# A change to a kernel

A Trainium2 kernel in Tile. Each change is traced through the code before it is run; then its result is given, and at the end why.

## The inputs

From the reference program:

~~~python
kernel_name = 'mk_adj_preln_d2_adj_64_8a1050'
~~~

The reference program's inputs, by name, type and shape:

~~~text
x: float32 [4096, 64]
adj: float32 [4096, 4096]
L0_gnn_weight: float32 [64, 64]
L0_gnn_bias: float32 [64]
L1_gnn_weight: float32 [64, 64]
L1_gnn_bias: float32 [64]
~~~

## The kernel

This version passes the check below. Parts that the changes do not touch are left out, as marked.

~~~python
import math
from contextlib import ExitStack
import numpy as np
import concourse.bass as bass
import concourse.tile as tile
from concourse import mybir
from concourse.masks import make_identity, make_lower_triangular
from concourse._compat import with_exitstack
F32 = mybir.dt.float32
BF16 = mybir.dt.bfloat16
F8 = mybir.dt.float8e4
AF = mybir.ActivationFunctionType
ALU = mybir.AluOpType
AX = mybir.AxisListType
PSUM = bass.MemoryType.PSUM
P = 128
LN_EPS = 1e-5
MIN_NORM = 1e-15
DEG_MIN = 1e-8
MAX_NEIGH = 100.0
CLIP2 = 2.0 * math.atanh(float(np.float32(1.0 - 1e-5)))
HALF_CLIP2 = float(np.float32(CLIP2 / 2.0))
CLIP2 = 2.0 * HALF_CLIP2
U_MIN = 2e-4
U_SLOPE = 2.0 * (2.0 / 3.0 - 8.0 / 15.0 * U_MIN)
Y_MIN = 2.0 ** -24
B_MIN = 1e-7
LN_SHIFT = 34
# ... lines 29 to 36 stand in the diff
    adj: bass.AP,
    w0: bass.AP,
    b0: bass.AP,
    w1: bass.AP,
    b1: bass.AP,
    out: bass.AP,
):
    nc = tc.nc
    N, D = x.shape
    NB = N // P
    SB = 4
    SW = SB * P
    NS = NB // SB
    DA = D + 2
    x_v = x.rearrange("(b p) c -> p b c", p=P)
    out_v = out.rearrange("(b p) c -> p b c", p=P)
    const = ctx.enter_context(tc.tile_pool(name="const", bufs=1))
    maskp = ctx.enter_context(tc.tile_pool(name="mask", bufs=1))
    vp = ctx.enter_context(tc.tile_pool(name="vp", bufs=1, space=bass.MemoryType.DRAM))
    nc.scalar.preload_act_table_set("natural_log_exp_and_others")
    ident = const.tile([P, P], F32, name="ident")
    make_identity(nc, ident)
    ones = const.tile([P, P], F32, name="ones")
    nc.vector.memset(ones, 1.0)
    shp_c = const.tile([P, 1], F32, name="shp_c")
    nc.vector.memset(shp_c, 0.5 * LN_SHIFT * LN2)
    shm_c = const.tile([P, 1], F32, name="shm_c")
    nc.vector.memset(shm_c, -0.5 * LN_SHIFT * LN2)
    low_c = const.tile([P, 1], F32, name="low_c")
    nc.vector.memset(low_c, U_SLOPE * U_MIN)
    one_deg = const.tile([P, D + 3], BF16, name="one_deg")
    nc.vector.memset(one_deg, 0.0)
    nc.vector.memset(one_deg[:, D + 2 : D + 3], 1.0)
    ident_b = const.tile([P, P], BF16, name="ident_b")
    nc.vector.tensor_copy(ident_b, ident)
    w0_sb = const.tile([D, D], F32, name="w0_sb")
    nc.scalar.dma_start(out=w0_sb, in_=w0)
    w1_sb = const.tile([D, D], F32, name="w1_sb")
    nc.scalar.dma_start(out=w1_sb, in_=w1)
    b0_sb = const.tile([P, D], F32, name="b0_sb")
    nc.scalar.dma_start(out=b0_sb, in_=b0.partition_broadcast(P))
    b1_sb = const.tile([P, D], F32, name="b1_sb")
    nc.scalar.dma_start(out=b1_sb, in_=b1.partition_broadcast(P))
    def cols(t, n=D):
        return t.unsqueeze(2).to_broadcast([t.shape[0], t.shape[1], n])
    def layernorm_relu(pool, xin, h, sq):
        mean = pool.tile([P, NB], F32, name="ln_mean")
        ve = pool.tile([P, NB], F32, name="ln_ve")
        r = pool.tile([P, NB], F32, name="ln_r")
        t = pool.tile([P, NB], F32, name="ln_t")
        nc.vector.tensor_reduce(mean, xin, AX.X, ALU.add)
        nc.vector.tensor_scalar(mean, mean, 1.0 / D, None, ALU.mult)
        nc.vector.tensor_tensor(h, xin, cols(mean), ALU.subtract)
        nc.scalar.activation(sq, h, AF.Square)
        nc.vector.tensor_reduce(ve, sq, AX.X, ALU.add)
        nc.vector.tensor_scalar(ve, ve, 1.0 / D, LN_EPS, ALU.mult, ALU.add)
        nc.scalar.activation(r, ve, AF.Ln)
        nc.scalar.activation(r, r, AF.Exp, scale=-0.5)
        nc.vector.tensor_tensor(t, r, r, ALU.mult)
        nc.vector.tensor_tensor(t, t, ve, ALU.mult)
        nc.vector.tensor_scalar(t, t, -0.5, 1.5, ALU.mult, ALU.add)
        nc.vector.tensor_tensor(r, r, t, ALU.mult)
        nc.vector.scalar_tensor_tensor(h, h, 0.0, cols(r), ALU.max, ALU.mult)
    masks = [maskp.tile([P, NB, SW], F8, name=f"mask{s}") for s in range(NS)]
    v_dram = vp.tile([N, D], F32, name="v_dram")
    with ExitStack() as l0:
        keep = l0.enter_context(tc.tile_pool(name="keep", bufs=1))
        hb = keep.tile([P, NB, DA + 1], F32, name="hb")
        lhs = keep.tile([DA, N], F32, name="lhs")
        bv = keep.tile([P, NB], F32, name="bv")
        ab = keep.tile([P, NB], F32, name="ab")
        rb = keep.tile([P, NB], F32, name="rb")
        sg = keep.tile([P, NB], F32, name="sg")
        nsg = keep.tile([P, NB], F32, name="nsg")
        kap = keep.tile([P, NB], F32, name="kap")
        with tc.tile_pool(name="prep", bufs=1) as prep, tc.tile_pool(
            name="prep_ps", bufs=2, space=PSUM
        ) as pps:
            xin = prep.tile([P, NB, D], F32, name="xin")
            nc.sync.dma_start(out=xin, in_=x_v)
            h = prep.tile([P, NB, D], F32, name="h")
            sq = prep.tile([P, NB, D], F32, name="sq")
            x2 = prep.tile([P, NB], F32, name="x2")
# ... lines 120 to 136 left out
                tp = pps.tile([P, SW], F32, name="tp")
# ... lines 138 to 140 left out
        adjp = l0.enter_context(tc.tile_pool(name="adjp", bufs=4))
# ... lines 142 to 145 left out
        fin = l0.enter_context(tc.tile_pool(name="fin", bufs=1))
        ps_u = l0.enter_context(tc.tile_pool(name="ps_u", bufs=2, space=PSUM))
        ps_a = l0.enter_context(tc.tile_pool(name="ps_a", bufs=2, space=PSUM))
        ps_g = l0.enter_context(tc.tile_pool(name="ps_g", bufs=2, space=PSUM))
        ps_m = l0.enter_context(tc.tile_pool(name="ps_m", bufs=2, space=PSUM))
# ... lines 151 to 156 left out
            tp = ps_m.tile([P, SW], F32, name="mi")
# ... lines 158 to 161 left out
            sp = ps_m.tile([P, SW], F32, name="mi")
# ... lines 163 to 174 left out
        def load(s, j):
            a_sb = adjp.tile([P, SB, P], F32, name="a_sb")
            nc.sync.dma_start(
                out=a_sb,
                in_=adj[bass.ts(s, SW), bass.ts(j, P)].rearrange("(b p) f -> p b f", p=P),
            )
            return a_sb
# ... lines 182 to 211 left out
        def transpose(t):
            a_ps = ps_a.tile([P, SW], BF16, name="a_ps")
            upper = t["a"].bitcast(BF16)
            for k in range(SB):
                nc.tensor.transpose(a_ps[:, bass.ts(k, P)], upper[:, k, 1 : 2 * P : 2], ident_b)
            nc.scalar.activation(masks[t["s"]][:, t["j"], :], a_ps, AF.Copy, saturate=False)
        def aggregate(t):
            s, j, r = t["s"], t["j"], t["r"]
            at = masks[s][:, j, :]
            g = t["gr"]["g"][0 : DA + 1, :]
            nc.tensor.matmul(g, lhsT=one_deg, rhs=at, start=(j == 0), stop=False)
            nc.vector.tensor_tensor(r, at, r, ALU.mult)
            nc.tensor.matmul(g, lhsT=hb[:, j, :], rhs=r, start=False, stop=(j == NB - 1))
        def finish(s, gr):
            bs = bass.ts(s, SB)
            gs = fin.tile([DA + 1, SW], F32, name="gs")
            nc.scalar.copy(gs, gr["g"][0 : DA + 1, :])
            gp = ps_m.tile([P, SW], F32, name="mi")
# ... lines 230 to 234 left out
            kd = fin.tile([P, SB], F32, name="kd")
# ... lines 236 to 256 left out
            tp = ps_m.tile([P, SW], F32, name="mi")
            for k in range(SB):
                nc.tensor.transpose(tp[0:D, bass.ts(k, P)], tmp[:, k, :], ident)
            at = fin.tile([DA + 1, SW], F32, name="gs")
            nc.scalar.copy(at[0:D, :], tp[0:D, :])
            tr = ps_m.tile([P, SW], F32, name="mi")
# ... lines 263 to 277 left out
        tiles = [(s, j) for s in range(NS) for j in range(NB)]
        live = {}
# ... lines 280 to 302 left out
    l1 = ctx.enter_context(tc.tile_pool(name="l1", bufs=1))
    x1 = l1.tile([P, NB, D], F32, name="x1")
    sup = l1.tile([P, NB, 2 * D], BF16, name="sup")
    sup3 = l1.tile([P, NB, D], BF16, name="sup3")
    tri_f = l1.tile([P, P], F32, name="tri_f")
    make_lower_triangular(nc, tri_f, val=1.0, diag=False)
    nc.vector.scalar_tensor_tensor(tri_f, ident, -BIG, tri_f, ALU.mult, ALU.add)
    before = l1.tile([P, P], BF16, name="before")
    nc.vector.tensor_copy(before, tri_f)
    rest = l1.tile([P, P], BF16, name="rest")
    nc.vector.tensor_scalar(rest, tri_f, -1.0, 1.0, ALU.mult, ALU.add)
    w_c = l1.tile([P, 1], F32, name="w_c")
    nc.vector.memset(w_c, -(BIG + W_SHIFT) * LN2)
    pair = l1.tile([P, D], F32, name="pair")
    nc.vector.tensor_tensor(pair, ident[:, 0:D], ident[:, D : 2 * D], ALU.add)
    rows = l1.tile([P, NB], mybir.dt.int32, name="rows")
    nc.gpsimd.iota(rows, pattern=[[P, NB]], base=0, channel_multiplier=1)
    with tc.tile_pool(name="mid", bufs=1) as mid, tc.tile_pool(name="mid2", bufs=2) as mid2, tc.tile_pool(
        name="mid_ps", bufs=2, space=PSUM
    ) as mps:
        nc.sync.dma_start(out=x1, in_=x_v)
        h = mid.tile([P, NB, D], F32, name="h1")
        sq = mid.tile([P, NB, D], F32, name="sq1")
        vn = mid.tile([P, NB], F32, name="vn")
        th = mid.tile([P, NB], F32, name="th")
# ... lines 328 to 345 left out
        for g in range(NS):
# ... lines 347 to 350 left out
            ht = mid2.tile([D, SW], F32, name="ht")
# ... lines 352 to 357 left out
            res = mid2.tile([P, SB, D], F32, name="res")
            nc.vector.tensor_copy(res, sp)
            parts = [sup[:, bs, 0:D], sup[:, bs, D : 2 * D], sup3[:, bs, :]]
            for n, part in enumerate(parts):
                nc.vector.tensor_copy(part, res)
                if n < 2:
                    nc.vector.tensor_tensor(res, res, part, ALU.subtract)
        nc.vector.tensor_tensor(x1, x1, b1_sb.unsqueeze(1).to_broadcast([P, NB, D]), ALU.add)
    wk = ctx.enter_context(tc.tile_pool(name="wk", bufs=8))
    fk = ctx.enter_context(tc.tile_pool(name="fk", bufs=2))
    def write(s, o_ps, pool):
        bs = bass.ts(s, SB)
        ot = fk.tile([P, SW], F32, name="ot")
        nc.scalar.mul(ot, o_ps, 2.0**W_SHIFT)
        rp = pool.tile([P, SW], F32, name=f"t{s % 4}")
        rpv = rp[:, 0 : SB * D].rearrange("p (k c) -> p k c", k=SB)
        for k in range(SB):
            nc.tensor.matmul(
                rpv[:, k, :], lhsT=ot[:, bass.ts(k, P)], rhs=pair, start=True, stop=True
            )
        o_sb = fk.tile([P, SB, D], F32, name="o_sb")
        nc.vector.tensor_tensor(o_sb, rpv, x1[:, bs, :], ALU.add)
        nc.sync.dma_start(out=out_v[:, bs, :], in_=o_sb)
    for half in range(2):
        with tc.tile_pool(name=f"ps_t{half}", bufs=1, space=PSUM) as ps_t, tc.tile_pool(
            name=f"ps_o{half}", bufs=1, space=PSUM
        ) as ps_o:
            groups = range(half * 4, half * 4 + 4)
            t_ps = {s: ps_t.tile([P, SW], F32, name=f"t{s % 4}") for s in groups}
            o_ps = {s: ps_o.tile([P, SW], F32, name=f"o{s % 4}") for s in groups}
            def gather(j, ws):
                for s, w in ws.items():
                    nc.tensor.matmul(
                        o_ps[s], lhsT=sup[:, j, :], rhs=w, start=(j == NB - 1), stop=(j == 0)
                    )
                for s, w in ws.items():
                    nc.tensor.matmul(
                        o_ps[s][0:D, :],
                        lhsT=sup3[:, j, :],
                        rhs=w,
                        start=False,
                        stop=(j == 0),
                        skip_group_check=True,
                    )
            with tc.manual_schedule():
                prev = None
                for j in reversed(range(NB)):
                    for s in groups:
                        nc.tensor.matmul(
                            t_ps[s],
                            lhsT=before,
                            rhs=masks[s][:, j, :],
                            start=(j == NB - 1),
                            stop=True,
                            skip_group_check=True,
                        )
                    if prev is not None:
                        gather(*prev)
                    ws = {}
                    for s in groups:
                        ws[s] = wk.tile([P, SW], BF16, name="w")
                        nc.scalar.activation(ws[s], t_ps[s], AF.Exp, bias=w_c, scale=-LN2)
                    if j:
                        for s in groups:
                            nc.tensor.matmul(
                                t_ps[s],
                                lhsT=rest,
                                rhs=masks[s][:, j, :],
                                start=False,
                                stop=False,
                                skip_group_check=True,
                            )
                    prev = (j, ws)
# ... lines 431 to 436 stand in the diff
    from concourse.bass_utils import run_bass_kernel_spmd as _run
    nc = _bacc.Bacc("TRN2", target_bir_lowering=False, num_devices=1)
    arrays, args = {}, []
    for name in _INS:
        a = np.ascontiguousarray(inputs[name])
        arrays[f"in_{name}"] = a
        args.append(
            nc.dram_tensor(f"in_{name}", a.shape, mybir.dt.from_np(a.dtype), kind="ExternalInput").ap()
        )
    args.append(nc.dram_tensor("out_0", (4096, 64), F32, kind="ExternalOutput").ap())
    with tile.TileContext(nc) as tc:
        kernel_body(tc, *args)
    r = _run(nc, [arrays], core_ids=[0])
    return r.results[0]["out_0"]
~~~

## The check

Each version is built for the chip and then run in the instruction-level simulator with its race detector on. The run must end, and the outputs must be finite and agree with the reference within bounds. A version can fail by a data race, a semaphore race, a deadlock, NaN or inf, wrong values, a read of memory that it has not written, or a refusal by the build. The simulator fills memory that was never written with NaN and refuses most reads of bytes that still belong to an earlier tile. Tile gives a tile its slot at its first write; tiles of one tag take their slots in the order in which the code first writes them, while other ready work may be reordered; a deadlock over slots is found when the kernel is built.

## Change 1, to the kernel above

~~~diff
--- before.py
+++ after.py
@@ -29,8 +29,17 @@
 LN2 = math.log(2.0)
 BIG = 128.0
 W_SHIFT = 26
+I32 = mybir.dt.int32
+QR = 1024
+CHUNK = 256
+CAND = 24
+MORE = 8
+MAIN = 64
+LIST = 104
+TAIL = LIST - MAIN
+REST = 64
 @with_exitstack
-def kernel_body(
+def dense_path(
     ctx: ExitStack,
     tc: tile.TileContext,
     x: bass.AP,
@@ -431,6 +440,699 @@
                 gather(*prev)
             for s in groups:
                 write(s, o_ps[s], ps_t)
+@with_exitstack
+def kernel_body(
+    ctx: ExitStack,
+    tc: tile.TileContext,
+    x: bass.AP,
+    adj: bass.AP,
+    w0: bass.AP,
+    b0: bass.AP,
+    w1: bass.AP,
+    b1: bass.AP,
+    out: bass.AP,
+):
+    nc = tc.nc
+    N, D = x.shape
+    NB = N // P
+    SB = 4
+    SW = SB * P
+    NS = NB // SB
+    NQ = N // QR
+    QB = QR // P
+    NG = P // 16
+    BL = NG + 1
+    DT = D + 1
+    HALF = N // 2
+    UC = 512
+    UT = HALF // UC
+    x_v = x.rearrange("(b p) c -> p b c", p=P)
+    out_v = out.rearrange("(b p) c -> p b c", p=P)
+    dram = ctx.enter_context(tc.tile_pool(name="dram", bufs=1, space=bass.MemoryType.DRAM))
+    tab_d = dram.tile([N, DT], F32, name="tab_d")
+    z_d = dram.tile([N, D], F32, name="z_d")
+    x1_d = dram.tile([N, D], F32, name="x1_d")
+    sup_d = dram.tile([N, 3 * D], BF16, name="sup_d")
+    tail_d = [dram.tile([P, 2, TAIL // 2], F32, name=f"tail_d{q}") for q in range(NQ)]
+    flag_d = dram.tile([1, 1], I32, name="flag_d")
+    def by_rows(t):
+        return t.rearrange("(b p) c -> p b c", p=P)
+    with ExitStack() as fast:
+        const = fast.enter_context(tc.tile_pool(name="const", bufs=1))
+        maskp = fast.enter_context(tc.tile_pool(name="mask", bufs=1))
+        nc.scalar.preload_act_table_set("natural_log_exp_and_others")
+        ident = const.tile([P, P], F32, name="ident")
+        make_identity(nc, ident)
+        ident_b = const.tile([P, P], BF16, name="ident_b")
+        nc.vector.tensor_copy(ident_b, ident)
+        shp_c = const.tile([P, 1], F32, name="shp_c")
+        nc.vector.memset(shp_c, 0.5 * LN_SHIFT * LN2)
+        shm_c = const.tile([P, 1], F32, name="shm_c")
+        nc.vector.memset(shm_c, -0.5 * LN_SHIFT * LN2)
+        b0_sb = const.tile([P, D], F32, name="b0_sb")
+        nc.scalar.dma_start(out=b0_sb, in_=b0.partition_broadcast(P))
+        b1_sb = const.tile([P, D], F32, name="b1_sb")
+        nc.scalar.dma_start(out=b1_sb, in_=b1.partition_broadcast(P))
+        w1_sb = const.tile([D, D], F32, name="w1_sb")
+        nc.scalar.dma_start(out=w1_sb, in_=w1)
+        w0_sb = const.tile([D + 2, DT], F32, name="w0_sb")
+        nc.vector.memset(w0_sb, 0.0)
+        nc.scalar.dma_start(out=w0_sb[0:D, 0:D], in_=w0)
+        nc.vector.tensor_copy(w0_sb[D : D + 2, D : D + 1], ident[D : D + 2, D : D + 1])
+        e_deg = ident[0 : D + 2, D + 1 : D + 2]
+        part_i = const.tile([P, 1], I32, name="part_i")
+        nc.gpsimd.iota(part_i, pattern=[[0, 1]], base=0, channel_multiplier=1)
+        grp_i = const.tile([P, 1], I32, name="grp_i")
+        nc.vector.tensor_scalar(grp_i, part_i, 4, None, ALU.logical_shift_right)
+        grp = const.tile([P, 1], F32, name="grp")
+        nc.vector.tensor_copy(grp, grp_i)
+        col8_i = const.tile([P, NG], I32, name="col8_i")
+        nc.gpsimd.iota(col8_i, pattern=[[1, NG]], base=0, channel_multiplier=0)
+        gm = const.tile([P, NG], F32, name="gm")
+        nc.vector.tensor_scalar(gm, col8_i, grp, None, ALU.is_equal)
+        pw_i = const.tile([P, 1], I32, name="pw_i")
+        nc.vector.tensor_scalar(pw_i, part_i, 15, None, ALU.bitwise_and)
+        nc.vector.tensor_scalar(pw_i, pw_i, 135, None, ALU.add)
+        nc.vector.tensor_scalar(pw_i, pw_i, 23, None, ALU.logical_shift_left)
+        OFF = P - NG
+        pk = const.tile([P, 2 * OFF + NG], BF16, name="pk")
+        nc.vector.memset(pk, 0.0)
+        nc.vector.tensor_scalar(pk[:, OFF : OFF + NG], gm, pw_i.bitcast(F32), None, ALU.mult)
+        gmb = const.tile([P, NG], BF16, name="gmb")
+        nc.vector.tensor_copy(gmb, gm)
+        jl_i = const.tile([1, UC], I32, name="jl_i")
+        nc.gpsimd.iota(jl_i, pattern=[[0, UC // CHUNK], [1, CHUNK]], base=0, channel_multiplier=0)
+        jl = const.tile([1, UC], BF16, name="jl")
+        nc.vector.tensor_copy(jl, jl_i)
+        ones_r = const.tile([1, P], BF16, name="ones_r")
+        nc.vector.memset(ones_r, 1.0)
+        ones_c = const.tile([P, 1], F32, name="ones_c")
+        nc.vector.memset(ones_c, 1.0)
+        NCH = HALF // CHUNK
+        choff_i = const.tile([P, NCH], I32, name="choff_i")
+        nc.gpsimd.iota(choff_i, pattern=[[CHUNK, NCH]], base=0, channel_multiplier=0)
+        choff = const.tile([P, NCH], F32, name="choff")
+        nc.vector.tensor_copy(choff, choff_i)
+        cg_i = const.tile([P, 1], I32, name="cg_i")
+        nc.vector.tensor_scalar(
+            cg_i, part_i, NG - 1, 16, ALU.bitwise_and, ALU.logical_shift_left
+        )
+        c_i = const.tile([P, 1], I32, name="c_i")
+        nc.vector.tensor_scalar(
+            c_i, part_i, 6, 19, ALU.logical_shift_right, ALU.logical_shift_left
+        )
+        cg = const.tile([P, 1], F32, name="cg")
+        nc.vector.tensor_tensor(cg, cg_i, c_i, ALU.add)
+        half_i = const.tile([P, 1], I32, name="half_i")
+        nc.vector.tensor_scalar(
+            half_i, part_i, 6, 11, ALU.logical_shift_right, ALU.logical_shift_left
+        )
+        half = const.tile([P, 1], F32, name="half")
+        nc.vector.tensor_copy(half, half_i)
+        row16_i = const.tile([P, 16], I32, name="row16_i")
+        nc.gpsimd.iota(row16_i, pattern=[[1, 16]], base=1, channel_multiplier=0)
+        row16 = const.tile([P, 16], F32, name="row16")
+        nc.vector.tensor_copy(row16, row16_i)
+        row128_i = const.tile([P, P], I32, name="row128_i")
+        nc.gpsimd.iota(row128_i, pattern=[[32, NG], [1, 16]], base=1, channel_multiplier=0)
+        row128 = const.tile([P, P], F32, name="row128")
+        nc.vector.tensor_copy(row128, row128_i)
+        full = const.tile([P, NQ, 6], F32, name="full")
+        nc.vector.memset(full, 0.0)
+        def cols(t, n=D):
+            return t.unsqueeze(2).to_broadcast([t.shape[0], t.shape[1], n])
+        def layernorm_relu(pool, xin, h, sq):
+            nb = xin.shape[1]
+            mean = pool.tile([P, nb], F32, name="ln_mean")
+            ve = pool.tile([P, nb], F32, name="ln_ve")
+            r = pool.tile([P, nb], F32, name="ln_r")
+            t = pool.tile([P, nb], F32, name="ln_t")
+            nc.vector.tensor_reduce(mean, xin, AX.X, ALU.add)
+            nc.vector.tensor_scalar(mean, mean, 1.0 / D, None, ALU.mult)
+            nc.vector.tensor_tensor(h, xin, cols(mean), ALU.subtract)
+            nc.scalar.activation(sq, h, AF.Square)
+            nc.vector.tensor_reduce(ve, sq, AX.X, ALU.add)
+            nc.vector.tensor_scalar(ve, ve, 1.0 / D, LN_EPS, ALU.mult, ALU.add)
+            nc.scalar.activation(r, ve, AF.Ln)
+            nc.scalar.activation(r, r, AF.Exp, scale=-0.5)
+            nc.vector.tensor_tensor(t, r, r, ALU.mult)
+            nc.vector.tensor_tensor(t, t, ve, ALU.mult)
+            nc.vector.tensor_scalar(t, t, -0.5, 1.5, ALU.mult, ALU.add)
+            nc.vector.tensor_tensor(r, r, t, ALU.mult)
+            nc.vector.scalar_tensor_tensor(h, h, 0.0, cols(r), ALU.max, ALU.mult)
+        masks = [maskp.tile([P, NB, SW], F8, name=f"mask{s}") for s in range(NS)]
+        with ExitStack() as l0:
+            keep = l0.enter_context(tc.tile_pool(name="keep", bufs=1))
+            hp = keep.tile([P, NB, 3, DT], BF16, name="hp")
+            bv = keep.tile([P, NB], F32, name="bv")
+            kap = keep.tile([P, NB], F32, name="kap")
+            adjp = l0.enter_context(tc.tile_pool(name="adjp", bufs=6))
+            ps_k = l0.enter_context(tc.tile_pool(name="ps_k", bufs=2, space=PSUM))
+            ps_a = l0.enter_context(tc.tile_pool(name="ps_a", bufs=2, space=PSUM))
+            ps_s = l0.enter_context(tc.tile_pool(name="ps_s", bufs=1, space=PSUM))
+            ps_m = l0.enter_context(tc.tile_pool(name="ps_m", bufs=2, space=PSUM))
+            lst = l0.enter_context(tc.tile_pool(name="lst", bufs=1))
+            with tc.tile_pool(name="prep", bufs=1) as prep, tc.tile_pool(name="prep2", bufs=1) as prep2:
+                xin = prep.tile([P, NB, D], F32, name="xin")
+                nc.sync.dma_start(out=xin, in_=x_v)
+                tab = prep.tile([P, NB, DT], F32, name="tab")
+                sq = prep.tile([P, NB, D], F32, name="sq")
+                x2 = prep.tile([P, NB], F32, name="x2")
+                ab = prep.tile([P, NB], F32, name="ab")
+                sg = prep.tile([P, NB], F32, name="sg")
+                h = tab[:, :, 1:DT]
+                layernorm_relu(prep, xin, h, sq)
+                nc.scalar.activation(sq, h, AF.Square)
+                nc.vector.tensor_reduce(x2, sq, AX.X, ALU.add)
+                nc.vector.tensor_scalar(bv, x2, -1.0, 1.0, ALU.mult, ALU.add)
+                nc.vector.tensor_scalar(ab, bv, -1.0, None, ALU.mult)
+                nc.vector.scalar_tensor_tensor(ab, bv, B_MIN, ab, ALU.max, ALU.max)
+                nc.vector.reciprocal(ab, ab)
+                nc.vector.tensor_scalar(kap, bv, MIN_NORM, 0.5, ALU.max, ALU.mult)
+                nc.vector.tensor_tensor(kap, kap, ab, ALU.mult)
+                nc.vector.tensor_scalar(sg, bv, 0.0, 2.0, ALU.is_ge, ALU.mult)
+                nc.vector.scalar_tensor_tensor(
+                    tab[:, :, 0:1], sg.unsqueeze(2), -1.0, ab.unsqueeze(2), ALU.add, ALU.mult
+                )
+                nc.sync.dma_start(out=by_rows(tab_d), in_=tab)
+                for g in range(NS):
+                    tp = ps_m.tile([P, SW], F32, name="mi")
+                    for k in range(SB):
+                        nc.tensor.transpose(tp[0:D, bass.ts(k, P)], h[:, g * SB + k, :], ident)
+                    ht = prep2.tile([D, SW], F32, name="ht")
+                    nc.scalar.copy(ht, tp[0:D, :])
+                    zp = ps_m.tile([P, SB, D], F32, name="mi")
+                    for k in range(SB):
+                        nc.tensor.matmul(
+                            zp[:, k, :], lhsT=ht[:, bass.ts(k, P)], rhs=w0_sb[0:D, 0:D],
+                            start=True, stop=True,
+                        )
+                    nc.scalar.copy(sq[:, bass.ts(g, SB), :], zp)
+                nc.sync.dma_start(out=by_rows(z_d), in_=sq)
+                for n in range(3):
+                    nc.vector.tensor_copy(hp[:, :, n, :], tab)
+                    if n < 2:
+                        nc.vector.tensor_tensor(tab, tab, hp[:, :, n, :], ALU.subtract)
+            gp = l0.enter_context(tc.tile_pool(name="gp", bufs=3))
+            blk = l0.enter_context(tc.tile_pool(name="blk", bufs=1))
+            blk2 = l0.enter_context(tc.tile_pool(name="blk2", bufs=2))
+            mid = l0.enter_context(tc.tile_pool(name="mid", bufs=1))
+            dts = []
+            for n in range(2):
+                t = blk.tile([P, BL, D + 2], F32, name=f"dt{n}")
+                nc.vector.memset(t[:, :, D + 1 : D + 2], 1.0)
+                dts.append(t)
+            quarters = {}
+            def load(q, n):
+                ct, part = divmod(n, 2)
+                if part == 0:
+                    key = ps_k.tile([P, UC], F32, name="key")
+                    nc.tensor.matmul(key, lhsT=ones_r, rhs=jl, start=True, stop=False)
+                    quarters[q]["key"] = key
+                key = quarters[q]["key"]
+                for c in range(2):
+                    for pair in range(2):
+                        a_ps = ps_a.tile([P, SB, 2, P], BF16, name="a_ps")
+                        for k2 in range(2):
+                            rb = part * 4 + pair * 2 + k2
+                            a_sb = adjp.tile([P, UC], F32, name="a_sb")
+                            lo = c * HALF + ct * UC
+                            nc.sync.dma_start(
+                                out=a_sb, in_=adj[bass.ts(q * QB + rb, P), lo : lo + UC]
+                            )
+                            upper = a_sb.bitcast(BF16)[:, 1 : 2 * UC : 2]
+                            at = OFF - c * 64 - rb * NG
+                            nc.tensor.matmul(
+                                key, lhsT=pk[:, at : at + P], rhs=upper, start=False,
+                                stop=(part == 1 and c == 1 and pair == 1 and k2 == 1),
+                            )
+                            for k in range(SB):
+                                nc.tensor.transpose(
+                                    a_ps[:, k, k2, :], upper[:, bass.ts(k, P)], ident_b
+                                )
+                        rb = q * QB + part * 4 + pair * 2
+                        jb = c * NB // 2 + ct * SB
+                        s, o = divmod(rb, SB)
+                        nc.scalar.activation(
+                            masks[s][:, jb : jb + SB, o * P : (o + 2) * P],
+                            a_ps.rearrange("p k b f -> p k (b f)"),
+                            AF.Copy,
+                            saturate=False,
+                        )
+            def search(q, n):
+                ct, part = divmod(n, 2)
+                if part == 0:
+                    return
+                key = quarters[q].pop("key")
+                cand = quarters[q]["cand"]
+                for k in range(UC // CHUNK):
+                    ch = ct * (UC // CHUNK) + k
+                    src = key[:, bass.ts(k, CHUNK)]
+                    nxt = lst.tile([P, CHUNK], F32, name="rest")
+                    for r in range(CAND // 8):
+                        top = cand[:, ch, r * 8 : r * 8 + 8]
+                        nc.vector.max(out=top, in_=src)
+                        if r < CAND // 8 - 1:
+                            nc.vector.match_replace(
+                                out=nxt, in_to_replace=top, in_values=src, imm_value=0.0
+                            )
+                            src = nxt
+            NCAND = NCH * CAND
+            def lists(q):
+                cand = quarters[q]["cand"]
+                fl = full[:, q, :]
+                nc.vector.tensor_reduce(fl[:, 0:1], cand[:, :, CAND - 1], AX.X, ALU.max)
+                nc.vector.tensor_scalar(fl[:, 0:1], fl[:, 0:1], 1.0 / CHUNK, None, ALU.mult)
+                k2 = lst.tile([P, NCAND + 3 * MORE], F32, name="k2")
+                joff = lst.tile([P, NCH, CAND], F32, name="joff")
+                ci = lst.tile([P, NCAND], I32, name="ci")
+                e = lst.tile([P, NCAND], I32, name="e")
+                p = lst.tile([P, NCAND], I32, name="p")
+                kk = lst.tile([P, NCAND], F32, name="kk")
+                w = cand.rearrange("p a b -> p (a b)")
+                jo = joff.rearrange("p a b -> p (a b)")
+                nc.vector.tensor_copy(ci, w)
+                nc.vector.tensor_scalar(ci, ci, CHUNK - 1, None, ALU.bitwise_and)
+                nc.vector.tensor_tensor(
+                    joff, ci.rearrange("p (a b) -> p a b", a=NCH), cols(choff, CAND), ALU.add
+                )
+                for n in range(4):
+                    wi = w.bitcast(I32)
+                    nc.vector.tensor_scalar(e, wi, 23, None, ALU.logical_shift_right)
+                    nc.vector.tensor_scalar(p, wi, 0x7F800000, None, ALU.bitwise_and)
+                    nc.vector.tensor_scalar(kk, e, -134.0, 2048.0, ALU.add, ALU.mult)
+                    dst = k2[:, 0:NCAND] if n == 0 else kk
+                    nc.vector.scalar_tensor_tensor(dst, kk, 0.0, jo, ALU.max, ALU.add)
+                    if n:
+                        top = k2[:, NCAND + (n - 1) * MORE : NCAND + n * MORE]
+                        nc.vector.max(out=top, in_=kk)
+                        nc.vector.tensor_scalar(
+                            fl[:, n : n + 1], top[:, MORE - 1 : MORE], 1.0 / 2048.0, None, ALU.mult
+                        )
+                    nc.vector.tensor_tensor(w, w, p.bitcast(F32), ALU.subtract)
+                nc.vector.tensor_reduce(fl[:, 4:5], w, AX.X, ALU.max)
+                nc.vector.tensor_scalar(fl[:, 4:5], fl[:, 4:5], 1.0 / CHUNK, None, ALU.mult)
+                el = lst.tile([P, LIST], F32, name="el")
+                src = k2
+                for r in range(LIST // 8):
+                    top = el[:, r * 8 : r * 8 + 8]
+                    nc.vector.max(out=top, in_=src)
+                    if r < LIST // 8 - 1:
+                        nc.vector.match_replace(
+                            out=k2, in_to_replace=top, in_values=src, imm_value=0.0
+                        )
+                nc.vector.tensor_scalar(
+                    fl[:, 5:6], el[:, LIST - 1 : LIST], 1.0 / 2048.0, None, ALU.mult
+                )
+                tl = lst.tile([P, 2, TAIL // 2], F32, name="tl")
+                over = el[:, MAIN:LIST].rearrange("p (t e) -> p e t", e=2)
+                nc.vector.tensor_scalar(tl, over, cg, None, ALU.add)
+                nc.vector.scalar_tensor_tensor(tl, over, 2048.0, tl, ALU.is_ge, ALU.mult)
+                nc.sync.dma_start(out=tail_d[q], in_=tl)
+                HP = 64 + QB
+                t2 = lst.tile([HP, NG * TAIL], F32, name="t2")
+                nc.vector.memset(t2, 0.0)
+                tv = tail_d[q].rearrange("(c b g) e t -> e c b g t", c=2, g=NG)
+                for n in range(2):
+                    for c in range(2):
+                        half_t = NG * TAIL // 2
+                        nc.sync.dma_start(
+                            out=t2[n * 64 : n * 64 + QB, c * half_t : (c + 1) * half_t].rearrange(
+                                "b (g t) -> b g t", g=NG
+                            ),
+                            in_=tv[n, c],
+                        )
+                tm = lst.tile([HP, REST], F32, name="tm")
+                for r in range(REST // 8):
+                    top = tm[:, r * 8 : r * 8 + 8]
+                    nc.vector.max(out=top, in_=t2)
+                    if r < REST // 8 - 1:
+                        nc.vector.match_replace(
+                            out=t2, in_to_replace=top, in_values=t2, imm_value=0.0
+                        )
+                nc.vector.tensor_scalar(
+                    fl[0:HP, 3:4], tm[:, REST - 1 : REST], 1.0 / 2048.0, None, ALU.mult
+                )
+                lt = ps_m.tile([64, P + HP], F32, name="mi")
+                nc.tensor.transpose(lt[:, 0:P], el[:, 0:MAIN], ident)
+                nc.tensor.transpose(lt[:, P : P + HP], tm, ident[0:HP, 0:HP])
+                li = blk2.tile([P, 64 + QB], I32, name="li")
+                idx = blk2.tile([P, 64 + QB], I32, name="idx")
+                row = blk2.tile([P, 64 + QB], F32, name="row")
+                for n in range(2):
+                    r64 = slice(n * 64, n * 64 + 64)
+                    nc.vector.tensor_copy(li[r64, 0:64], lt[:, r64])
+                    nc.vector.tensor_copy(
+                        li[r64, 64 : 64 + QB], lt[:, P + n * 64 : P + n * 64 + QB]
+                    )
+                hi = lst.tile([P, 64 + QB], I32, name="hi")
+                nc.vector.tensor_scalar(idx, li, 2047, None, ALU.bitwise_and)
+                nc.vector.tensor_scalar(idx[:, 0:64], idx[:, 0:64], half, None, ALU.add)
+                nc.vector.tensor_scalar(
+                    hi, li, 19, 11, ALU.logical_shift_right, ALU.logical_shift_left
+                )
+                nc.vector.tensor_tensor(idx, idx, hi, ALU.bitwise_or)
+                nc.vector.tensor_scalar(
+                    li, li, 11, 255, ALU.logical_shift_right, ALU.bitwise_and
+                )
+                nc.vector.tensor_copy(row, li)
+                quarters[q]["idx"] = idx
+                quarters[q]["row"] = row
+            def gather(t):
+                q, rb = t["q"], t["rb"]
+                idx = quarters[q]["idx"]
+                g = t["g"] = gp.tile([P, BL, DT], F32, name="g")
+                for b in range(BL):
+                    k = rb * NG + b if b < NG else 64 + rb
+                    nc.gpsimd.indirect_dma_start(
+                        out=g[:, b, :],
+                        out_offset=None,
+                        in_=tab_d,
+                        in_offset=bass.IndirectOffsetOnAxis(ap=idx[:, k : k + 1], axis=0),
+                    )
+            def onehots(t):
+                q, rb = t["q"], t["rb"]
+                R = q * QB + rb
+                row = quarters[q]["row"]
+                rm = t["rm"] = blk2.tile([P, 2, NG, 16], F32, name="rm")
+                rt = t["rt"] = blk2.tile([P, 2, P], F32, name="rt")
+                nc.vector.tensor_tensor(
+                    rm[:, 1],
+                    cols(row[:, bass.ts(rb, NG)], 16),
+                    row16.unsqueeze(1).to_broadcast([P, NG, 16]),
+                    ALU.is_equal,
+                )
+                nc.vector.tensor_scalar(
+                    rt[:, 1, :], row128, row[:, 64 + rb : 65 + rb], None, ALU.is_equal
+                )
+                mp = ps_m.tile([P, 2, P], F32, name="mi")
+                nc.tensor.transpose(mp[:, 0, :], rm[:, 1].rearrange("p a b -> p (a b)"), ident)
+                nc.tensor.transpose(mp[:, 1, :], rt[:, 1, :], ident)
+                mt = blk.tile([P, 2, P], BF16, name="mt")
+                nc.scalar.copy(mt, mp)
+                sa = t["sa"] = ps_s.tile([P, NG, D], F32, name="sa")
+                sb = t["sb"] = ps_s.tile([P, NG + DT], F32, name="sb")
+                for n in range(3):
+                    hx = blk2.tile([P, NG, DT], BF16, name="hx")
+                    nc.vector.tensor_tensor(
+                        hx,
+                        hp[:, R, n, :].unsqueeze(1).to_broadcast([P, NG, DT]),
+                        cols(gmb, DT),
+                        ALU.mult,
+                    )
+                    st = {"start": n == 0, "stop": n == 2, "skip_group_check": True}
+                    nc.tensor.matmul(sa, lhsT=mt[:, 0, :], rhs=hx[:, :, 1:DT], **st)
+                    nc.tensor.matmul(sb[:, 0:NG], lhsT=mt[:, 0, :], rhs=hx[:, :, 0], **st)
+                for n in range(3):
+                    st = {"start": n == 0, "stop": n == 2, "skip_group_check": True}
+                    nc.tensor.matmul(sb[:, NG:], lhsT=mt[:, 1, :], rhs=hp[:, R, n, :], **st)
+            def differ(t):
+                g, sa, sb = t["g"], t["sa"], t["sb"]
+                d = t["d"] = dts[t["n"] % 2]
+                nc.vector.tensor_tensor(d[:, 0:NG, 0:D], g[:, 0:NG, 1:DT], sa, ALU.subtract)
+                nc.vector.tensor_tensor(
+                    d[:, NG, 0:D], g[:, NG, 1:DT], sb[:, BL:], ALU.subtract
+                )
+                w = t["w"] = blk2.tile([P, BL], F32, name="w")
+                nc.vector.tensor_tensor(w, g[:, :, 0], sb[:, 0:BL], ALU.mult)
+                rj = t["rj"] = blk2.tile([P, BL], F32, name="rj")
+                nc.vector.scalar_tensor_tensor(
+                    rj, g[:, :, 0], -1.0, g[:, :, 0], ALU.mult, ALU.max
+                )
+                s = t["s"] = blk.tile([P, BL, D], F32, name="s")
+                nc.scalar.activation(s, d[:, :, 0:D], AF.Square)
+            def weigh(t, stage):
+                d, w = t["d"], t["w"]
+                if stage == 0:
+                    d2 = d[:, :, D]
+                    nc.vector.tensor_reduce(d2, t["s"], AX.X, ALU.add)
+                    t["u"] = u = blk2.tile([P, BL], F32, name="u")
+                    t["q_"] = qq = blk2.tile([P, BL], F32, name="qq")
+                    t["r"] = blk2.tile([P, BL], F32, name="r")
+                    t["dd"] = dd = blk2.tile([P, BL], F32, name="dd")
+                    t["s2"] = s2 = blk2.tile([P, BL], F32, name="s2")
+                    nc.vector.tensor_tensor(w, w, d2, ALU.mult)
+                    nc.vector.scalar_tensor_tensor(u, w, -1.0, w, ALU.mult, ALU.max)
+                    nc.vector.tensor_scalar(dd, u, U_MIN, -U_SLOPE, ALU.min, ALU.mult)
+                    nc.vector.tensor_scalar(u, u, U_MIN, None, ALU.max)
+                    nc.vector.tensor_scalar(s2, w, 0.0, 2.0, ALU.is_ge, ALU.mult)
+                    nc.vector.scalar_tensor_tensor(qq, s2, -1.0, u, ALU.add, ALU.add)
+                    nc.vector.scalar_tensor_tensor(qq, qq, Y_MIN, u, ALU.max, ALU.mult)
+                    nc.scalar.activation(qq, qq, AF.Ln, scale=2.0 ** -LN_SHIFT)
+                    nc.scalar.activation(t["r"], qq, AF.Exp, bias=shm_c, scale=-0.5)
+                    nc.scalar.activation(qq, qq, AF.Exp, bias=shp_c, scale=0.5)
+                elif stage == 1:
+                    u = t["u"]
+                    nc.vector.tensor_tensor(u, u, t["q_"], ALU.add)
+                    nc.scalar.activation(u, u, AF.Ln, bias=1.0, scale=2.0)
+                else:
+                    u, s2, r, dd, rm, rt = (t[k] for k in ("u", "s2", "r", "dd", "rm", "rt"))
+                    nc.vector.tensor_scalar(s2, s2, -HALF_CLIP2, CLIP2, ALU.mult, ALU.add)
+                    nc.vector.scalar_tensor_tensor(u, u, CLIP2, s2, ALU.min, ALU.max)
+                    nc.vector.tensor_tensor(r, u, r, ALU.mult)
+                    nc.vector.scalar_tensor_tensor(r, dd, U_SLOPE * U_MIN, r, ALU.add, ALU.add)
+                    nc.vector.tensor_tensor(r, r, t["rj"], ALU.mult)
+                    nc.vector.tensor_tensor(
+                        rm[:, 0], rm[:, 1], cols(r[:, 0:NG], 16), ALU.mult
+                    )
+                    nc.vector.tensor_scalar(
+                        rt[:, 0, :], rt[:, 1, :], r[:, NG:BL], None, ALU.mult
+                    )
+            def aggregate(t):
+                d, rm, rt = t["d"], t["rm"], t["rt"]
+                gp_ = ps_m.tile([P, 2, P], F32, name="mi")
+                ag = gp_[0 : D + 2]
+                nc.tensor.matmul(
+                    ag, lhsT=d[:, NG, :], rhs=rt, start=True, stop=True, skip_group_check=True
+                )
+                for b in range(NG):
+                    nc.tensor.matmul(
+                        ag[:, :, b * 16 : b * 16 + 16], lhsT=d[:, b, :], rhs=rm[:, :, b, :],
+                        start=False, stop=True, skip_group_check=True,
+                    )
+                t["gs"] = gs = blk.tile([D + 2, 2, P], F32, name="gs")
+                nc.scalar.copy(gs, ag)
+            def transform(t):
+                gs = t["gs"]
+                yp = ps_m.tile([P, D + 2], F32, name="mi")
+                nc.tensor.matmul(
+                    yp[:, 0:DT], lhsT=gs[:, 0, :], rhs=w0_sb, start=True, stop=True
+                )
+                nc.tensor.matmul(
+                    yp[:, DT : D + 2], lhsT=gs[:, 1, :], rhs=e_deg, start=True, stop=True,
+                    skip_group_check=True,
+                )
+                q = t["q"]
+                if "y" not in quarters[q]:
+                    quarters[q]["y"] = mid.tile([P, QB, D + 2], F32, name="y")
+                nc.vector.tensor_copy(quarters[q]["y"][:, t["rb"], :], yp)
+            def middle(q):
+                bs = bass.ts(q, QB)
+                y = quarters[q]["y"]
+                z = mid.tile([P, QB, D], F32, name="z")
+                nc.sync.dma_start(out=z, in_=by_rows(z_d)[:, bs, :])
+                xq = mid.tile([P, QB, D], F32, name="xq")
+                nc.sync.dma_start(out=xq, in_=x_v[:, bs, :])
+                kd = mid.tile([P, QB], F32, name="kd")
+                ka = mid.tile([P, QB], F32, name="ka")
+                vn = mid.tile([P, QB], F32, name="vn")
+                th = mid.tile([P, QB], F32, name="th")
+                sq = mid.tile([P, QB, D], F32, name="sqm")
+                v = y[:, :, 0:D]
+                nc.vector.tensor_scalar(
+                    kd.unsqueeze(2), y[:, :, D + 1 : D + 2], DEG_MIN, None, ALU.max
+                )
+                nc.vector.reciprocal(kd, kd)
+                nc.vector.tensor_tensor(kd, kd, kap[:, bs], ALU.mult)
+                nc.vector.tensor_tensor(ka, kd, bv[:, bs], ALU.mult)
+                nc.vector.tensor_tensor(
+                    kd.unsqueeze(2), kd.unsqueeze(2), y[:, :, D : D + 1], ALU.mult
+                )
+                nc.vector.tensor_tensor(v, v, cols(ka), ALU.mult)
+                nc.vector.tensor_tensor(z, z, cols(kd), ALU.mult)
+                nc.vector.tensor_tensor(v, v, z, ALU.subtract)
+                nc.vector.tensor_tensor(
+                    v, v, b0_sb.unsqueeze(1).to_broadcast([P, QB, D]), ALU.add
+                )
+                nc.scalar.activation(sq, v, AF.Square)
+                nc.vector.tensor_reduce(vn, sq, AX.X, ALU.add)
+                nc.vector.tensor_scalar(vn, vn, MIN_NORM * MIN_NORM, None, ALU.max)
+                nc.scalar.activation(vn, vn, AF.Sqrt)
+                nc.scalar.activation(th, vn, AF.Tanh)
+                nc.vector.reciprocal(vn, vn)
+                nc.vector.tensor_tensor(th, th, vn, ALU.mult)
+                nc.vector.tensor_tensor(v, v, cols(th), ALU.mult)
+                nc.vector.tensor_tensor(xq, xq, v, ALU.add)
+                h = z
+                sup = mid.tile([P, QB, 3 * D], BF16, name="supq")
+                layernorm_relu(mid, xq, h, sq)
+                for g in range(QB // SB):
+                    gs = bass.ts(g, SB)
+                    tp = ps_m.tile([P, SW], F32, name="mi")
+                    for k in range(SB):
+                        nc.tensor.transpose(tp[0:D, bass.ts(k, P)], h[:, g * SB + k, :], ident)
+                    ht = mid.tile([D, SW], F32, name="ht1")
+                    nc.scalar.copy(ht, tp[0:D, :])
+                    sp = ps_m.tile([P, SB, D], F32, name="mi")
+                    for k in range(SB):
+                        nc.tensor.matmul(
+                            sp[:, k, :], lhsT=ht[:, bass.ts(k, P)], rhs=w1_sb, start=True, stop=True
+                        )
+                    res = sq[:, gs, :]
+                    nc.vector.tensor_copy(res, sp)
+                    for n in range(3):
+                        part = sup[:, gs, n * D : n * D + D]
+                        nc.vector.tensor_copy(part, res)
+                        if n < 2:
+                            nc.vector.tensor_tensor(res, res, part, ALU.subtract)
+                nc.vector.tensor_tensor(
+                    xq, xq, b1_sb.unsqueeze(1).to_broadcast([P, QB, D]), ALU.add
+                )
+                nc.sync.dma_start(out=by_rows(sup_d)[:, bs, :], in_=sup)
+                nc.sync.dma_start(out=by_rows(x1_d)[:, bs, :], in_=xq)
+            def begin(q):
+                quarters[q] = {"cand": lst.tile([P, NCH, CAND], F32, name="cand")}
+            share = [[0], [1], [2, 3], [4], [5], [6, 7], [], []]
+            order = [(q, rb) for q in reversed(range(NQ)) for rb in range(QB)]
+            with tc.manual_schedule():
+                begin(NQ - 1)
+                for n in range(8):
+                    load(NQ - 1, n)
+                    search(NQ - 1, n)
+                lists(NQ - 1)
+                live = {}
+                for n in range(len(order) + 2):
+                    new, old, done = None, live.get(n - 1), live.get(n - 2)
+                    if n < len(order):
+                        q, rb = order[n]
+                        new = live[n] = {"q": q, "rb": rb, "n": n}
+                        gather(new)
+                        nxt = share[rb] if q else []
+                        if q and rb == 0:
+                            begin(q - 1)
+                    else:
+                        nxt = []
+                    if done:
+                        transform(done)
+                    if old:
+                        weigh(old, 0)
+                    for k in nxt[:1]:
+                        load(q - 1, k)
+                        search(q - 1, k)
+                    if old:
+                        weigh(old, 1)
+                    if new:
+                        onehots(new)
+                    for k in nxt[1:]:
+                        load(q - 1, k)
+                        search(q - 1, k)
+                    if old:
+                        weigh(old, 2)
+                        aggregate(old)
+                    if new:
+                        differ(new)
+                        if q and rb == 6:
+                            lists(q - 1)
+                    if done:
+                        live.pop(n - 2)
+                        if done["rb"] == QB - 1:
+                            middle(done["q"])
+            fm = mid.tile([P, 1], F32, name="fm")
+            nc.vector.tensor_reduce(fm, full, AX.XY, ALU.max)
+            nc.vector.tensor_scalar(fm, fm, 1.0, None, ALU.is_ge)
+            fp = ps_m.tile([P, 1], F32, name="mi")
+            nc.tensor.matmul(fp[0:1, :], lhsT=fm, rhs=ones_c, start=True, stop=True)
+            fi = mid.tile([1, 1], I32, name="fi")
+            nc.vector.tensor_copy(fi, fp[0:1, :])
+            nc.sync.dma_start(out=flag_d, in_=fi)
+        l1b = fast.enter_context(tc.tile_pool(name="l1b", bufs=1))
+        tri_f = l1b.tile([P, P], F32, name="tri_f")
+        make_lower_triangular(nc, tri_f, val=1.0, diag=False)
+        nc.vector.scalar_tensor_tensor(tri_f, ident, -BIG, tri_f, ALU.mult, ALU.add)
+        before = l1b.tile([P, P], BF16, name="before")
+        nc.vector.tensor_copy(before, tri_f)
+        rest = l1b.tile([P, P], BF16, name="rest_b")
+        nc.vector.tensor_scalar(rest, tri_f, -1.0, 1.0, ALU.mult, ALU.add)
+        w_c = l1b.tile([P, 1], F32, name="w_c")
+        nc.vector.memset(w_c, -(BIG + W_SHIFT) * LN2)
+        pair = l1b.tile([P, D], F32, name="pair")
+        nc.vector.tensor_tensor(pair, ident[:, 0:D], ident[:, D : 2 * D], ALU.add)
+        x1 = l1b.tile([P, NB, D], F32, name="x1")
+        nc.sync.dma_start(out=x1, in_=by_rows(x1_d))
+        sup = [l1b.tile([P, QB, 3 * D], BF16, name=f"sup{q}") for q in range(NQ)]
+        for q in reversed(range(NQ)):
+            nc.sync.dma_start(out=sup[q], in_=by_rows(sup_d)[:, bass.ts(q, QB), :])
+        wk = fast.enter_context(tc.tile_pool(name="wk", bufs=8))
+        fk = fast.enter_context(tc.tile_pool(name="fk", bufs=2))
+        def write(s, o_ps, pool):
+            bs = bass.ts(s, SB)
+            ot = fk.tile([P, SW], F32, name="ot")
+            nc.scalar.mul(ot, o_ps, 2.0**W_SHIFT)
+            rp = pool.tile([P, SW], F32, name=f"t{s % 4}")
+            rpv = rp[:, 0 : SB * D].rearrange("p (k c) -> p k c", k=SB)
+            for k in range(SB):
+                nc.tensor.matmul(
+                    rpv[:, k, :], lhsT=ot[:, bass.ts(k, P)], rhs=pair, start=True, stop=True
+                )
+            o_sb = fk.tile([P, SB, D], F32, name="o_sb")
+            nc.vector.tensor_tensor(o_sb, rpv, x1[:, bs, :], ALU.add)
+            nc.sync.dma_start(out=out_v[:, bs, :], in_=o_sb)
+        for hf in range(2):
+            with tc.tile_pool(name=f"ps_t{hf}", bufs=1, space=PSUM) as ps_t, tc.tile_pool(
+                name=f"ps_o{hf}", bufs=1, space=PSUM
+            ) as ps_o:
+                groups = range(hf * 4, hf * 4 + 4)
+                t_ps = {s: ps_t.tile([P, SW], F32, name=f"t{s % 4}") for s in groups}
+                o_ps = {s: ps_o.tile([P, SW], F32, name=f"o{s % 4}") for s in groups}
+                def collect(j, ws):
+                    for s, w in ws.items():
+                        nc.tensor.matmul(
+                            o_ps[s], lhsT=sup[j // QB][:, j % QB, 0 : 2 * D], rhs=w, start=(j == NB - 1), stop=(j == 0)
+                        )
+                    for s, w in ws.items():
+                        nc.tensor.matmul(
+                            o_ps[s][0:D, :],
+                            lhsT=sup[j // QB][:, j % QB, 2 * D :],
+                            rhs=w,
+                            start=False,
+                            stop=(j == 0),
+                            skip_group_check=True,
+                        )
+                with tc.manual_schedule():
+                    prev = None
+                    for j in reversed(range(NB)):
+                        for s in groups:
+                            nc.tensor.matmul(
+                                t_ps[s],
+                                lhsT=before,
+                                rhs=masks[s][:, j, :],
+                                start=(j == NB - 1),
+                                stop=True,
+                                skip_group_check=True,
+                            )
+                        if prev is not None:
+                            collect(*prev)
+                        ws = {}
+                        for s in groups:
+                            ws[s] = wk.tile([P, SW], BF16, name="w")
+                            nc.scalar.activation(ws[s], t_ps[s], AF.Exp, bias=w_c, scale=-LN2)
+                        if j:
+                            for s in groups:
+                                nc.tensor.matmul(
+                                    t_ps[s],
+                                    lhsT=rest,
+                                    rhs=masks[s][:, j, :],
+                                    start=False,
+                                    stop=False,
+                                    skip_group_check=True,
+                                )
+                        prev = (j, ws)
+                    collect(*prev)
+                for s in groups:
+                    write(s, o_ps[s], ps_t)
+    full_lists = nc.values_load(flag_d[0:1, 0:1])
+    with tc.If(full_lists > 0):
+        dense_path(tc, x, adj, w0, b0, w1, b1, out)
 _INS = ["x", "adj", "L0_gnn_weight", "L0_gnn_bias", "L1_gnn_weight", "L1_gnn_bias"]
 def kernel(**inputs):
     import concourse.bacc as _bacc
~~~

### Trace

1. The diff hunk by hunk.
 - Constants: I32, QR=1024, CHUNK=256, CAND=24, MORE=8, MAIN=64, LIST=104, TAIL=40, REST=64. The old body is renamed `dense_path`.
 - New `kernel_body` setup: DRAM tiles tab_d, z_d, x1_d, sup_d, tail_d, flag_d; the pool `const` with pk, jl, row16, row128, full.
 - Layer 0: pools keep, adjp (6), ps_k/ps_a/ps_m (2 each), ps_s (1), lst, prep, prep2, gp (3), blk, blk2 (2), mid.
 - Functions load, search, lists, gather, onehots, differ, weigh, aggregate, transform, middle, under `manual_schedule`.
 - A flag goes to `flag_d`; layer 1 reads x1_d and sup_d; then `tc.If(full_lists > 0)` runs the dense path.

2. PSUM banks in layer 0. key is 512 fp32, one bank, times 2. a_ps is 4·2·128 bf16 = 2048 B, times 2. sa is 8·64·4 = 2048 B and sb is 73·4 B, one bank each. mi takes 2. The total is 8, exactly full. Layer 1 uses 4+4 after l0 closes.

3. SBUF at the peak, in bytes with 32-byte padding. Masks 131072. const 7456 (jl_i 2048, jl 1024, ident, row128_i and row128 512 each, pk 512, w0_sb 288, the rest small). keep 12480+256 = 12736. adjp 12288. lst 8896 (rest 1024, cand 768, k2 864, joff/ci/e/p/kk 3840, el 416, tl 160, t2 1280, tm 256, hi 288). gp 3·2368 = 7104. blk 4800+512+2304+1024 = 8640. blk2 2·4416 = 8832. mid 13696 (y 2112, z/xq/sqm/ht1 8192, supq 3072, small 320). The sum is 210720 against about 208 KiB, about 212,800 B, so about 2,100 B remain. The prep phase needs less: about 28 KB in place of 38272.

4. Does the key stay exact? `pw_i` becomes (p&15)+135 shifted by 23, which is 2^(8+i). A full column gives 2^24−256, plus jl ≤ 255, below 2^24. `at = OFF - c*64 - rb*NG` runs from 120 to 0, and pk is 248 wide, so at+128 ≤ 248. The output partition is c·64+rb·8+group. `start=True` comes only from the ones_r/jl matmul, which covers the whole bank, and the transposes go to a_ps in other banks.

5. The decode. For edge i, `e-134` is i+1, so kk = (i+1)·2048+joff, at most 34815. Without an edge the exponent is ≤ 134 and the max with 0 leaves joff < 2048. Subtracting p four times peels four rows, and `fl[:,4:5]` catches a fifth. Keys in one chunk differ through jl, so match_replace removes the right ones.

6. The tail. cg adds g·65536 + c·2^19, which stays exact in fp32. tail_d[q] viewed "(c b g) e t" has b=8 and tv[n,c] is [8,8,20]; the destination is 8 partitions from n·64 and 160 of 320 columns. `memset(t2)` precedes it, so rows 8..63 are zero rather than NaN. Row code 32g+i+1 ≤ 240 fits `& 255` and agrees with row128's pattern [[32,8],[1,16]] base 1. The c bit gives (v>>19)<<11 = 2048.

7. `fl[0:HP, 3:4]` overwrites what n=3 wrote in `fl[:, n:n+1]` on partitions 0..71. Does that break a value? It drops only the overflow report for eight or more columns having four edges within sixteen rows. The lists are unaffected. The guard is not weakened: eight columns with four edges also have a second edge, so `fl[:, 1:2]` rises on the same partition; for a sparse adjacency crossing that limit is improbable, and for a dense one fl 0, 4 and 5 rise.

8. Indices for the gather. lt[0:64, 0:128] is copied to li by halves, and partitions 64..127 get `half`=2048. Main idx ≤ 4095, and unused slots have joff or 0, so the access stays in the 4096 rows. Their row code is 0, which matches no one-hot, so sa and w are 0. u is then raised to U_MIN, qq stays positive, and Ln is finite.

9. Bits in shared banks. sb[:,0:8] finishes three matmuls before sb[:,8:73] starts; the second start clears bits, not data. In yp, column 65 starts after columns 0..64 are done. In aggregate the first matmul, over all [66,2,128], starts and sets the bits; the eight others use start=False and add. sa interleaves with sb in a different bank.

10. Slots in code order. idx/row: lists(q−1) runs at rb=6, q's pair still serves rb=7, two slots suffice, and q+1's readers are past. cand: begin at rb 0, first written after lists(q) read the old one. rm/rt: n and n−1 live, two slots. g: differ(n) reads it in the same trip. gs: transform(n−1) precedes aggregate(n) in the next trip. s: weigh stage 0 reads it before the next differ. y: middle(q) ends the trip before transform of (q−1, 0). key: one live over rb 0→1, 2, 3→4, 5. mi tiles are drained in place. No cycle appears. share covers all 0..7 before lists at rb=6.

11. The first written columns of d. Column 65 is memset to 1, 0..63 come from differ, 64 from the reduce in weigh(0), all before aggregate. e_deg picks row 65, the count, and w0_sb[64,64]=1 picks the d2 sum.

12. The algebra. (1−x²+|d|²)(−x)+(1−x²)y equals bv·d − |d|²x. middle has ka = kd·bv and subtracts z times kd·y[D], with z = hW; they agree. hp holds three bf16 parts, 24 bits, so self differences cancel.

13. Operand rules. differ reads g from SBUF and one PSUM tensor. GpSimd ops touch only SBUF/DRAM. lhsT/rhs dtypes pair as bf16/bf16 or F32/F32. Vector copies from PSUM start at partitions 0 and 64. As the Trainium skill's PSUM page states, one matmul output stays within a bank; sa fills one exactly.

14. DRAM. tab is written to tab_d before it is reduced in place by the hp loop; tile tracking orders that, as it does the sup_d and x1_d reads and the flag load. Out is written by both paths, the second inside the If after the first. How `values_load` and a manual schedule inside an If behave is not shown.

15. Weighing. The overwritten flag found in step 7 is no fault, since `fl[:, 1:2]` rises wherever the lost value would. The remaining risks are the margin of about 2,100 B and the If around the dense path. The riskiest new access is the indirect gather by idx, closed by `tensor_scalar(idx, li, 2047, None, ALU.bitwise_and)`. The forecast is that the version passes.

Verdict before the run: it passes the check (chance of passing: 77 in 100).

### Result

The version passed the check. It also gave the right result on a Trainium2 chip.

## Why change 1 passed

A near version deadlocked:

~~~text
DeadlockException: Deadlock detected!
Tile rest_481 (needed by I-482, InstMatchReplace from kernel.py::692) is waiting for a slot of tag 'rest' (without tag= or offset=, a tile's tag is its name) of pool 'lst' (bufs=1); all of that tag's slots are held by rest_478.
Tile key_635 (needed by I-636, InstMatmult from kernel.py::646) is waiting for a slot of tag 'key' (without tag= or offset=, a tile's tag is its name) of pool 'ps_k' (bufs=2); all of that tag's slots are held by key_347, key_491.
[cut]
~~~

From that version to this one (the hunks that bear on the fault; 4 others are left out):

~~~diff
--- before.py
+++ after.py
@@ -685,9 +689,9 @@
                     ch = ct * (UC // CHUNK) + k
                     src = key[:, bass.ts(k, CHUNK)]
+                    nxt = lst.tile([P, CHUNK], F32, name="rest")
                     for r in range(CAND // 8):
                         top = cand[:, ch, r * 8 : r * 8 + 8]
                         nc.vector.max(out=top, in_=src)
                         if r < CAND // 8 - 1:
-                            nxt = lst.tile([P, CHUNK], F32, name="rest")
                             nc.vector.match_replace(
                                 out=nxt, in_to_replace=top, in_values=src, imm_value=0.0
~~~

The place most likely to break is the single-slot tag `rest` in `search`. `CAND // 8` is 3, so `match_replace` runs at r=0 and r=1. Now `nxt = lst.tile(...)` stands before the r loop. The r=0 replace writes it from `key`, and the r=1 replace has `out=nxt` with `src = nxt`, in place in the same tile. The last `max` at r=2 is its final reader, and the next chunk's tile is first written after that in code order, so one slot is enough.

The near version made the tile inside `if r < CAND // 8 - 1:`. At r=1 the replace then read the r=0 tile and wrote a new one. That matches `rest_481 (needed by I-482, InstMatchReplace ...)` waiting on `rest_478`: the holder can be released only after I-482 has read it, and I-482 cannot start without the slot. The `key_635` line, with `key_347` and `key_491` holding both slots, is likely a consequence, because the stalled `search` never finishes reading `key`.

The rule comes from the message and the stated slot behaviour: with `bufs=1`, an instruction must not read one tile of a tag and first-write another. The other hunks are not printed; the one shown is enough to explain this message.

The trace in hindsight. No step examined the slot of `rest`; step 3 counts only its bytes. Step 10 lists the slots of many tags and ends "No cycle appears", which is true, but it passes over the one tag on which the near version deadlocked. Step 5 mentions `match_replace` for key values alone.

Step 13 is false at "lhsT/rhs dtypes pair as bf16/bf16 or F32/F32": in layer 1 `before` and `rest` are BF16 and `rhs=masks[s][:, j, :]` is F8. Its "Vector copies from PSUM start at partitions 0 and 64" holds only for the destinations `li[r64, ...]`: `lt` is `[64, P + HP]`, so the reads start at partition 0.

The bank total of 8 and the 210720 bytes recount correctly. The result settles that the space fits and that the `tc.If` builds. Step 7's overwritten `fl[0:HP, 3:4]` is in the passing version. Its "improbable" is a guess about data, and step 14 leaves `values_load` open.

To carry over. When a loop chains `match_replace` through a pool with `bufs=1`, check whether each trip makes a new tile of the tag while the same instruction still reads the previous one; one tile made before the loop and updated in place needs a single slot.
